# A change to a kernel

A Trainium2 kernel in raw Bass. Each change is traced through the code before it is run; then its result is given, and at the end why.

## The inputs

From the reference program:

~~~python
kernel_name = 'mk_vit_tower_d1_tok_img512_r4_8607b3'
~~~

The reference program's inputs, by name, type and shape:

~~~text
x: float32 [128, 3, 64, 64]
L0_tok_w: float32 [128, 768]
L0_tok_b: float32 [128]
L0_attn_qkv_w: float32 [384, 128]
L0_attn_proj_w: float32 [128, 128]
L0_attn_proj_b: float32 [128]
L0_ffn_router_w: float32 [128, 8]
L0_ffn_router_b: float32 [8]
L0_ffn_Wi: float32 [8, 128, 512]
L0_ffn_Wh: float32 [8, 128, 512]
L0_ffn_b: float32 [8, 512]
L0_ffn_Wo: float32 [8, 128, 128]
L0_ffn_bo: float32 [8, 128]
~~~

## The kernel

This version passes the check below. Parts that the changes do not touch are left out, as marked.

~~~python
from contextlib import ExitStack
import concourse.bass as bass
from concourse import mybir
ALU = mybir.AluOpType
ACT = mybir.ActivationFunctionType
AX_X = mybir.AxisListType.X
F32 = mybir.dt.float32
F16 = mybir.dt.float16
I32 = mybir.dt.int32
P = 128
IMAGES = 128
PATCHES = 16
TOKENS = IMAGES * PATCHES
KCH = 6
DH = 16
EXPERTS, TOPK = 8, 2
GATES = 4 * P
ROW_TILES = 4
SUPER = ROW_TILES * P
NSUPER = TOKENS // SUPER
TILES = NSUPER * ROW_TILES
STREAMS = 2
ROUNDS = NSUPER // STREAMS
# ... lines 24 to 26 left out
LINKS = 72
BIG = 3.0e38
TINY = 2.0 ** -100
W_TOP = 16.0
SUM_SCALE = 2.0 ** -10
EXPONENT = 0x7F800000
# ... lines 33 to 38 stand in the diff
BODIES = IMAGES // UNROLL
C_IDENT = 0
C_BAND = 128
C_OWN = 160
C_RANK = 166
C_COLS = 174
def vit_moe_lstm_kernel(nc, patches, tok_w, tok_b, qkv_w, proj_w, proj_b, router_w, router_b,
                        w_in, w_hid, gate_b, w_out, out_b, consts, out):
    with ExitStack() as ctx:
        def sb(name, shape, dt=F32):
            return ctx.enter_context(nc.sbuf_tensor(name, shape, dt))
        def sem(name):
            return ctx.enter_context(nc.semaphore(name))
# ... lines 52 to 59 stand in the diff
        tokb = sb("tokb", [P, 1])
        qkvw = sb("qkvw", [P, 3, P])
# ... lines 62 to 66 left out
        w16 = sb("w16", [P, EXPERTS, 4, GATES], F16)
        sums = sb("sums", [P, 2, EXPERTS])
# ... lines 69 to 75 stand in the diff
        sizes = {"pt": KCH * SUPER, "hT": SUPER, "h1": SUPER, "xn": SUPER, "xnT": SUPER, "qT": SUPER,
                 "kx": 2 * SUPER, "vt": SUPER, "s_a": SUPER, "s_b": SUPER, "s_e": SUPER, "s_p": SUPER,
                 "axT": 2 * SUPER, "oT": SUPER}
        work = sb("work", [P, sum(sizes.values())])
        B = []
        for flat in (work[:, :], mix[:, :, :].rearrange("p e n -> p (e n)")):
            at, one = 0, {}
# ... lines 83 to 95 left out
        logits = sb("logits", [P, TILES, EXPERTS])
        rt = sb("rt", [P, 8, TILES])
        xm = sb("xm", [P, 2, 2, SEQ], F16)
        h16 = sb("h16", [P, 2, 2, SEQ], F16)
        hc = sb("hc", [P, SEQ])
        base = mix[:, :, :].rearrange("p e n -> p (e n)")[:, sum(sizes.values()):sum(sizes.values()) + EXPERTS * GATES]
        base = base.rearrange("p (e n) -> p e n", e=EXPERTS)
# ... lines 103 to 126 stand in the diff
            heads = quads[z][:, :, 0:256].rearrange("p j (t h q) -> p h j t q", t=ROW_TILES, h=2)
            return ([heads[:, h] for h in range(2)],
# ... lines 129 to 133 left out
        def _(sp):
# ... lines 135 to 148 left out
            sp.dma_start(rb_sb[:, :], router_b.partition_broadcast(P)).then_inc(S["w_small_in"], 16)
            sp.dma_start(w32[:, :, 0, :], w_in.rearrange("e p n -> p e n")).then_inc(S["w_in_in"], 16)
            sp.dma_start(base, w_in[:, BIAS_ROW, :].partition_broadcast(P)).then_inc(S["w_in_in"], 16)
            sp.dma_start(w32[:, :, 1, :], w_hid.rearrange("e p n -> p e n")).then_inc(S["w_hid_in"], 16)
            for z in range(STREAMS):
# ... lines 154 to 160 stand in the diff
                src = scr_m[2 * n:2 * n + 2, :, :].rearrange("s k b -> (s k b)")
                sp.dma_start(mst[:, half, :], src.partition_broadcast(P)).then_inc(pair["m_in"][half], 16)
            def load_weights(n, half):
                src = scr_c[2 * n:2 * n + 2, :, :].rearrange("s k b -> (s k b)")
                sp.dma_start(cst_s[:, half, :], src.partition_broadcast(P)).then_inc(pair["c_in"][half], 16)
            def store_tile(t):
                sp.wait_ge(S["y_ready"], t + 1)
# ... lines 168 to 191 stand in the diff
                        sp.wait_ge(pair["hc_done"][1], s + 2)
                        load_weights(n, half)
# ... lines 194 to 199 left out
        def _(pe):
            def tiles(z, bank):
                return [quads[z][:, bank, t * P:(t + 1) * P] for t in range(ROW_TILES)]
# ... lines 203 to 217 left out
                                  start=c == 0, stop=c == KCH - 1)
                m.then_inc(pair["embedded"][z], 1)
# ... lines 220 to 230 stand in the diff
                    turn_rows(z, 1, [B[z]["hT"][:, t * P:(t + 1) * P] for t in range(ROW_TILES)], "h1_tr")
                warm_up(0, 3, 4)
# ... lines 233 to 243 left out
                for z in range(STREAMS):
# ... lines 245 to 248 left out
                    for t in range(ROW_TILES):
                        for c in range(4):
                            for j in range(4):
                                tok = slice(t * P + 32 * j, t * P + 32 * j + 32)
                                m = pe.matmul(quads[z][32 * j:32 * j + 32, c, t * 64:(t + 1) * 64],
# ... lines 254 to 261 stand in the diff
                if last:
                    warm_up(1, 3, KCH)
# ... lines 264 to 283 left out
                    m.then_inc(pair["proj_ready"][z], 1)
# ... lines 285 to 322 stand in the diff
                    if n == 0:
# ... lines 324 to 330 left out
                if n == 2:
                    m.then_inc(pair["gates_ready"][g], 1)
            def turn(g, s):
                pe.wait_ge(pair["row_ready"][g], s + 1)
# ... lines 335 to 377 stand in the diff
                if s + 2 < IMAGES:
                    from_inputs(0, s + 2, 1 - par, (0,))
# ... lines 380 to 383 left out
        def _(act):
# ... lines 385 to 402 left out
            def weights_high(first, count):
                act.wait_ge(S["scale_ready"], 1)
# ... lines 405 to 418 stand in the diff
                    own_head(z, B[z]["kx"][:, 1, :], quads[z][:, 1, :], 1).then_inc(pair["kx_ready"][z], 1)
                for z in range(STREAMS):
                    act.wait_ge(pair["scores_ready"][z], i + 1)
                    s_all = quads[z][:, :, 0:256].rearrange("p c (r i k) -> p c r i k", i=2, k=PATCHES)
                    for n, dst in enumerate(("s_b", "s_e")):
                        ins = own_head(z, B[z][dst].rearrange("p (c r k) -> p c r k", c=4, k=PATCHES),
                                       s_all[:, :, :, n, :], n + 2)
                    ins.then_inc(pair["split_ready"][z], 1)
                for w in range(2):
# ... lines 428 to 435 stand in the diff
                        ins = own_head(z, B[z]["ax"].rearrange("p (r k) -> p r k", k=32)
                                       [:, :, n * PATCHES:(n + 1) * PATCHES],
                                       B[z]["s_p"].rearrange("p (r k) -> p r k", k=PATCHES), n + 2)
                    ins.then_inc(pair["ax_ready"][z], 1)
                if not last:
                    embedding(1, i + 1)
                for z in range(STREAMS):
# ... lines 443 to 451 stand in the diff
                    act.activation(h2[:, bass.ds((i * STREAMS + z) * ROW_TILES, ROW_TILES), :], B[z]["h1"], ACT.Copy)
                for z in range(STREAMS):
                    copy(z, i, "xn2_tr", B[z]["xnT"], 1, "xn2T_ready")
                    act.wait_ge(pair["xn2T_ready"][z], i + 1)
                    act.activation(xT[:, 0, bass.ds((i * STREAMS + z) * SUPER, SUPER)], B[z]["xnT"], ACT.Copy
# ... lines 457 to 469 stand in the diff
                    act.wait_ge(pair["gates_ready"][g], s + 1)
                act.activation(gt[:, g, gates], gate_bank[g][par][:, gates], ACT.Tanh, scale=unscaled
                               ).then_inc(pair[ready][g], 1)
            def cell_tanh(g, s):
                act.wait_ge(pair["c_ready"][g], s + 1)
                act.activation(thc[:, g, :], gt[:, g, 4 * P:5 * P], ACT.Tanh, scale=0.5
                               ).then_inc(pair["thc_ready"][g], 1)
            def state_high(g, s):
                act.wait_ge(pair["tr_ready"][g], s + 1)
                act.activation(h16[:, s % 2, 0, g * HALF:(g + 1) * HALF], turned[g][:, 0:P], ACT.Copy
                               ).then_inc(pair["h_ready"][g], 1)
# ... lines 481 to 486 stand in the diff
                gate_tanh(0, s, par, O, "o_ready")
# ... lines 488 to 490 left out
                gate_tanh(1, s, par, IFG, "ifg_ready")
                if not end:
# ... lines 493 to 498 stand in the diff
            dve.wait_ge(S["w_small_in"], 16 * 6)
            def weights_power():
                dve.wait_ge(S["sums_ready"], 1)
                top, power, inverse = (scl[:, n:n + 1] for n in range(3))
                dve.tensor_reduce(top, sums[:, 1, :], AX_X, ALU.max).then_inc(S["power_done"], 1)
# ... lines 504 to 513 left out
                dve.tensor_scalar(scale, inverse, W_TOP, None, ALU.mult).then_inc(S["scale_ready"], 1)
            def weights_low(first, count):
                for e in range(first, first + count):
                    dve.wait_ge(S["scale_ready"], 1)
                    dve.wait_ge(S["high_ready"], e + 1)
# ... lines 519 to 524 stand in the diff
                    if before[z] is not None:
                        done, per_round, n = before[z]
                        dve.wait_ge(done, i * per_round + n)
                    if after is not None:
                        dve.wait_ge(pair[after][z], i * times[0] + times[1])
                    ins = op(z)
# ... lines 531 to 553 left out
                def stt(out, a, s1, b, op0, op1):
# ... lines 555 to 561 stand in the diff
                            dve.wait_ge(pair["h2_ready"][z], i + 1)
                        else:
                            dve.wait_ge(pair[after][z], i + 1)
                        for t in range(ROW_TILES):
                            count[0] += 1
                            dve.bn_stats(bn[:, z, t, :], rows(z, t)).then_inc(S["dve_done"], 1)
                        before[z] = (S["dve_done"], LINKS, count[0])
# ... lines 569 to 588 stand in the diff
                            dve.wait_ge(pair[copied][z], i + 1)
                        for t in range(ROW_TILES):
                            ins = ts(B[z]["xn"][:, t, :], B[z]["h1"][:, t, :], st[:, z, 0, t:t + 1],
                                     st[:, z, 4, t:t + 1], ALU.subtract, ALU.mult)
                            if t % 2 == 1:
                                ins.then_inc(pair[ready][z], 1)
                        before[z] = (pair[ready][z], 2, 2)
                def keys(a):
                    return a.rearrange("p (r k) -> p r k", k=PATCHES)
                def per_row(z, n):
# ... lines 599 to 612 stand in the diff
                    one(z, lambda z: tt(keys(B[z]["s_b"]), keys(B[z]["s_a"]), band, ALU.add))
# ... lines 614 to 619 left out
                for w in range(2):
# ... lines 621 to 623 left out
                    dst = "s_p" if w == 0 else "s_e"
# ... lines 625 to 627 left out
                            shift(z, 1)
# ... lines 629 to 637 stand in the diff
                    ins.then_inc(pair["oT_ready"][z], 1)
# ... lines 639 to 699 stand in the diff
                                         in0=gt[:, g, 0:2 * P].rearrange("p (a u) -> p a u", u=P), scalar=1.0,
                                         in1=gt[:, g, 2 * P:].rearrange("p (a u) -> p a u", a=2)[:, :, 0:P],
                                         op0=ALU.add, op1=ALU.mult).then_inc(pair["prod_ready"][g], 1)
# ... lines 703 to 707 left out
            def cols(g):
                return slice(g * HALF, (g + 1) * HALF)
# ... lines 710 to 717 left out
            def weighted_state(g, s):
                half, in_half = s // 2 % 2, s % 2
                dve.wait_ge(pair["c_in"][half], (s // 4 + 1) * 16)
                if s == IMAGES - 1:
                    dve.wait_ge(pair["tr_ready"][g], s + 1)
                dve.wait_ge(pair["mixed"][g], s + 1)
# ... lines 724 to 747 stand in the diff
                state_row(0, s)
# ... lines 749 to 760 left out
                    state_low(1, s)
# ... lines 762 to 774 stand in the diff
                pool.memset(h16[:, :, 1, g * HALF:(g + 1) * HALF], 0.0).then_inc(pair["low_ready"][g], 1)
            for par in range(2):
                pool.memset(xm[:, par, 0, :], 2.0).then_inc(S["ones_ready"], 1)
                pool.memset(xm[:, par, 1, :], 0.0).then_inc(S["ones_ready"], 1)
# ... lines 779 to 785 left out
            for e in range(EXPERTS):
                cell_gate = w32[:, e, :, 2 * P:3 * P]
                pool.tensor_scalar(cell_gate, cell_gate, 2.0, None, ALU.mult).then_inc(S["cell_ready"], 1)
            pool.wait_ge(S["w_out_in"], 32)
            pool.tensor_scalar(bo2[:, :], bo2[:, :], 2.0, None, ALU.mult).then_inc(S["ones_ready"], 1)
# ... lines 791 to 796 stand in the diff
                at = s % (2 * UNROLL) * PATCHES
                pool.tensor_tensor(ring[:, 4 * g:4 * g + 4, at:at + PATCHES], by_choice[:, :, 0, :],
                                   by_choice[:, :, 1, :], ALU.add).then_inc(pair["mixed"][g], 1)
# ... lines 800 to 818 left out
    for n, scale in enumerate((DH ** -0.5, 1.0, 0.5)):
# ... lines 820 to 852 left out
~~~

## The check

Each version is built for the chip and then run in the instruction-level simulator with its race detector on. The run must end, and the outputs must be finite and agree with the reference within bounds. A version can fail by a data race, a semaphore race, a deadlock, NaN or inf, wrong values, a read of memory that it has not written, or a refusal by the build. The simulator fills memory that was never written with NaN and refuses most reads of bytes that still belong to an earlier tile.

## Change 1, to the kernel above

~~~diff
--- before.py
+++ after.py
@@ -33,6 +33,9 @@
 TWICE_BIAS = float(254 << 23)
 IN_HI, IN_LO, HID_HI, HID_LO = range(4)
 BIAS_ROW = P - 1
+TABLES = {2: 22, 3: 28}
+ROUTE_EXP = 13
+LATE_BIAS = 8
 SEQ = EXPERTS * TOPK * PATCHES
 HALF = SEQ // 2
 UNROLL = P // PATCHES
@@ -52,8 +55,9 @@
         quads = [ctx.enter_context(nc.psum_tensor(f"quad{z}", [P, 4, 512], F32)) for z in range(2)]
         gate_bank = [[quads[0][:, 2 * g + par, :] for par in range(2)] for g in range(2)]
         turned = [quads[1][:, g, :] for g in range(2)]
+        router_bank = [quads[1][:, 2 + z, 0:ROW_TILES * EXPERTS] for z in range(2)]
         y_bank = [quads[1][:, 2 + n, 0:P] for n in range(2)]
-        bias_bank = [quads[1][:, n, :] for n in range(NSUPER)]
+        bias_bank = [quads[0][:, 3, :], quads[0][:, 0, :]]
         cst = sb("cst", [P, C_COLS])
         ident = cst[:, C_IDENT:C_IDENT + P]
         tokw = sb("tokw", [P, KCH, P])
@@ -69,7 +73,7 @@
         scl = sb("scl", [P, 5])
         scale, unscale = scl[:, 3:4], scl[:, 4:5]
         wo = sb("wo", [P, EXPERTS, P])
-        bo2 = sb("bo2", [2 * EXPERTS, P])
+        bo2 = sb("bo2", [P, P])
         h2 = sb("h2", [P, TILES, P])
         xT = sb("xT", [P, 2, TOKENS], F16)
         mix = sb("mix", [P, EXPERTS, TOKENS])
@@ -103,24 +107,27 @@
         ring = mix[:, :, :].rearrange("p e n -> p (e n)")[:, 0:2 * EXPERTS * P].rearrange("p (e n) -> p e n", e=EXPERTS)
         gt = work[:, 0:12 * P].rearrange("p (g n) -> p g n", g=2)
         prod = work[:, 12 * P:16 * P].rearrange("p (g n) -> p g n", g=2)
-        cst_s = work[:, 16 * P:16 * P + 4 * SEQ].rearrange("p (h n) -> p h n", h=2)
-        h_row = work[:, 25 * P:27 * P].rearrange("p (g n) -> p g n", g=2)
-        thc = work[:, 29 * P:31 * P].rearrange("p (g n) -> p g n", g=2)
-        mst = work[:, 31 * P:35 * P].bitcast(F16).rearrange("p (h n) -> p h n", h=2)
-        ck = work[:, 35 * P:39 * P].rearrange("p (t n) -> p t n", t=TILES)
-        ckT = work[0:2 * SEQ // PATCHES, 39 * P:55 * P]
-        maskT = work[0:2 * SEQ // PATCHES, 55 * P:63 * P].bitcast(F16)
-        lg = work[:, 63 * P:68 * P].rearrange("p (n t e) -> p n t e", n=5, t=TILES)
+        h_row = work[:, 16 * P:18 * P].rearrange("p (g n) -> p g n", g=2)
+        thc = work[:, 18 * P:20 * P].rearrange("p (g n) -> p g n", g=2)
+        bias_sb = work[:, 0:2 * SUPER].rearrange("p (n c) -> p n c", n=2)
+        upper = mix[:, :, :].rearrange("p e n -> p (e n)")[:, sum(sizes.values()):]
+        ck = upper[:, 0:4 * P].rearrange("p (t n) -> p t n", t=TILES)
+        ckT_all = upper[:, 4 * P:20 * P]
+        ckT = ckT_all[0:2 * SEQ // PATCHES, :]
+        maskT = upper[0:2 * SEQ // PATCHES, 20 * P:28 * P].bitcast(F16)
+        mst = upper[:, 28 * P:32 * P].bitcast(F16).rearrange("p (h n) -> p h n", h=2)
+        cst_s = upper[:, 32 * P:32 * P + 4 * SEQ].rearrange("p (h n) -> p h n", h=2)
+        lg = upper[:, 40 * P:40 * P + 3 * TILES // ROUNDS * EXPERTS].rearrange("p (n t e) -> p n t e", n=3, e=EXPERTS)
         scr_c = nc.dram_tensor("scr_c", [IMAGES, 16, PATCHES], F32).ap()
         scr_m = nc.dram_tensor("scr_m", [IMAGES, 16, PATCHES], F16).ap()
         names = """const_in tok_w_in w_small_in w_out_in w_in_in w_hid_in bias_in diff_ready
             cell_ready sum_ready sums_ready power_done scale_ready high_ready w_low ones_ready dve_done routed gap_ready gexp_ready ck_ready zeroed xT_ready
-            xm_ready bias_psum bias_added y_psum y_ready y_out""".split()
+            xm_ready bias_cleared ckT_cleared bias_psum bias_copied bias_added y_psum y_ready y_out""".split()
         S = {n: sem(n) for n in names}
         names = """patches_in patches_first embedded hT_ready h1_tr h1_ready xn_ready xn_tr xnT_ready qkv_ready
             q_copied v_copied kx_ready scores_ready split_ready shifted exp_ready p_ready ax_ready axT_ready
             heads_ready half_ready oT_ready proj_ready h2_ready xn2_ready xn2_tr xn2T_ready xT_hi xT_lo router_ready ck_tr
-            ckT_ready scr_stored m_in c_in gates_ready ifg_ready o_ready prod_ready c_ready tr_ready thc_ready
+            ckT_ready maskT_ready c_stored m_stored m_in c_in gates_ready ifg_ready o_ready prod_ready c_ready tr_ready thc_ready
             row_ready h_ready low_ready hc_done mixed""".split()
         pair = {n: [sem(f"{n}{z}") for z in range(2)] for n in names}
         def head_parts(z):
@@ -154,7 +161,8 @@
                 sp.wait_ge(pair["embedded"][z], 1)
                 load_patches(z, 1)
             sp.dma_start(wo[:, :, :], w_out.rearrange("e p n -> p e n")).then_inc(S["w_out_in"], 16)
-            sp.dma_start(bo2[:, :], out_b).then_inc(S["w_out_in"], 16)
+            sp.wait_ge(S["bias_cleared"], 1)
+            sp.dma_start(bo2[0:2 * EXPERTS, :], out_b).then_inc(S["w_out_in"], 16)
             sp.wait_ge(S["diff_ready"], EXPERTS)
             sp.dma_start(w32[BIAS_ROW:P, :, 0, :], gate_b.unsqueeze(0)).then_inc(S["bias_in"], 16)
             def load_masks(n, half):
@@ -168,24 +176,28 @@
                 sp.dma_start(out_v[:, t:t + 1, :], h2[:, t:t + 1, :]).then_inc(S["y_out"], 16)
             def store_routing(n):
                 z, window = n % STREAMS, slice(n * SUPER, (n + 1) * SUPER)
-                sp.wait_ge(pair["ckT_ready"][z], n // STREAMS + 1)
-                for scr, src in ((scr_m, maskT[16:32, window]), (scr_c, ckT[0:16, window])):
-                    sp.dma_start(scr[bass.ds(n * 32, 32), :, :].rearrange("s k b -> k s b"),
-                                 src.rearrange("k (s b) -> k s b", b=PATCHES)).then_inc(pair["scr_stored"][z], 16)
+                for ready, scr, src, stored in (("ckT_ready", scr_c, ckT[0:16, window], "c_stored"),
+                                                ("maskT_ready", scr_m, maskT[16:32, window], "m_stored")):
+                    sp.wait_ge(pair[ready][z], n // STREAMS + 1)
+                    sp.dma_start(scr[n * 32:(n + 1) * 32, :, :].rearrange("s k b -> k s b"),
+                                 src.rearrange("k (s b) -> k s b", b=PATCHES)).then_inc(pair[stored][z], 16)
             store_routing(0)
             store_routing(1)
-            sp.wait_ge(pair["scr_stored"][0], 32)
+            sp.wait_ge(pair["m_stored"][0], 16)
             for half in range(2):
                 load_masks(half, half)
+            sp.wait_ge(pair["c_stored"][0], 16)
             for half in range(2):
                 load_weights(half, half)
-            store_routing(2)
-            store_routing(3)
-            for z in range(STREAMS):
-                sp.wait_ge(pair["scr_stored"][z], 32 * ROUNDS)
             for t in range(BODIES):
                 for s in range(t * UNROLL, (t + 1) * UNROLL, 2):
                     n, half = s // 2 + 2, s // 2 % 2
+                    if s in (TABLES[2] + 4, TABLES[3] + 4):
+                        store_routing(2 + (s == TABLES[3] + 4))
+                    if n < IMAGES // 2 and n % 16 == 0:
+                        z, stored = n // 16 % STREAMS, n // 16 // STREAMS + 1
+                        sp.wait_ge(pair["c_stored"][z], stored * 16)
+                        sp.wait_ge(pair["m_stored"][z], stored * 16)
                     if n < IMAGES // 2:
                         sp.wait_ge(S["xm_ready"], s + 2)
                         load_masks(n, half)
@@ -220,11 +232,27 @@
             def warm_up(z, bank, times):
                 for _ in range(times):
                     pe.matmul(quads[z][:, bank, :], tokw[:, 0, :], tokw[:, 1:5, :], start=True, stop=True)
+            def turn_routing(n, dst):
+                for t in range(ROW_TILES):
+                    m = pe.transpose(dst[:, t * P:(t + 1) * P], ck[:, n * ROW_TILES + t, :], ident)
+                m.then_inc(pair["ck_tr"][n % STREAMS], 1)
             pe.wait_ge(S["tok_w_in"], 16)
             for z in range(STREAMS):
                 embed(z, 0)
             pe.wait_ge(S["w_small_in"], 16 * 6)
             pe.wait_ge(S["const_in"], 16)
+            def gates(g, par):
+                return gate_bank[g][par]
+            def from_inputs(g, s, par, passes=range(3), alone=False):
+                pe.wait_ge(S["xm_ready"], s + 1)
+                for n in passes:
+                    part, w = ((0, IN_HI), (0, IN_LO), (1, IN_HI))[n]
+                    for q in range(4):
+                        e = 4 * g + q
+                        m = pe.matmul(gates(g, par)[32 * q:32 * q + 32], xm[:, par, part, 32 * e:32 * e + 32],
+                                      w16[:, e, w, :], start=n == 0, stop=alone and n == 2)
+                if alone:
+                    m.then_inc(pair["gates_ready"][g], 1)
             def attention(i, last):
                 for z in range(STREAMS):
                     pe.wait_ge(pair["hT_ready"][z], i + 1)
@@ -254,8 +282,21 @@
                                               qT[32 * c:32 * c + 32, tok], kx[32 * c:32 * c + 32, :, tok],
                                               start=True, stop=True)
                     m.then_inc(pair["scores_ready"][z], 1)
-                if not last:
-                    pe.wait_ge(pair["split_ready"][0], i + 1)
+                pe.wait_ge(pair["split_ready"][0], i + 1)
+                if last:
+                    pe.wait_ge(S["ck_ready"], 1)
+                    for n in range(2):
+                        turn_routing(n, quads[0][0:4 * EXPERTS, 1 + n, :])
+                    pe.wait_ge(S["w_out_in"], 32)
+                    pe.wait_ge(S["ones_ready"], 4 + 1)
+                    for n in range(2):
+                        pe.wait_ge(pair["ckT_ready"][n], 1)
+                        for t in range(n * ROW_TILES, (n + 1) * ROW_TILES):
+                            m = pe.matmul(bias_bank[n][:, t % ROW_TILES * P:(t % ROW_TILES + 1) * P],
+                                          ckT[0:2 * EXPERTS, t * P:(t + 1) * P], bo2[0:2 * EXPERTS, :],
+                                          start=True, stop=True)
+                        m.then_inc(S["bias_psum"], 1)
+                else:
                     embed(0, i + 1)
                 pe.wait_ge(pair["split_ready"][1], i + 1)
                 pe.wait_ge(pair["exp_ready"][0], i * 2 + 2)
@@ -285,38 +326,20 @@
                 warm_up(0, 3, 4)
                 for z in range(STREAMS):
                     turn_normed(z, 1, i, "xn2_ready", "xn2_tr")
+                if last:
+                    pe.wait_ge(S["high_ready"], EXPERTS)
+                    pe.wait_ge(S["w_low"], EXPERTS)
+                    pe.wait_ge(S["ones_ready"], 4 + 1)
+                    for g in range(2):
+                        from_inputs(g, 0, 0, alone=True)
                 for z in range(STREAMS):
                     pe.wait_ge(pair["xn2T_ready"][z], i + 1)
                     for t in range(ROW_TILES):
-                        m = pe.matmul(quads[z][:, 2, t * EXPERTS:(t + 1) * EXPERTS],
+                        m = pe.matmul(router_bank[z][:, t * EXPERTS:(t + 1) * EXPERTS],
                                       B[z]["xnT"][:, t * P:(t + 1) * P], rw_sb[:, :], start=True, stop=True)
                     m.then_inc(pair["router_ready"][z], 1)
             for i in range(ROUNDS):
                 attention(i, i == ROUNDS - 1)
-            pe.wait_ge(S["ck_ready"], 1)
-            for n in range(NSUPER):
-                z, bank = n % STREAMS, 2 + n // STREAMS
-                for t in range(ROW_TILES):
-                    m = pe.transpose(tiles(z, bank)[t][0:4 * EXPERTS, :], ck[:, n * ROW_TILES + t, :], ident)
-                m.then_inc(pair["ck_tr"][z], 1)
-            pe.wait_ge(S["ones_ready"], 4 + 1)
-            for n in range(NSUPER):
-                pe.wait_ge(pair["ckT_ready"][n % STREAMS], n // STREAMS + 1)
-                for t in range(ROW_TILES):
-                    at = (n * ROW_TILES + t) * P
-                    m = pe.matmul(bias_bank[n][:, t * P:(t + 1) * P], ckT[0:2 * EXPERTS, at:at + P], bo2[:, :],
-                                  start=True, stop=True)
-                m.then_inc(S["bias_psum"], 1)
-            def gates(g, par):
-                return gate_bank[g][par]
-            def from_inputs(g, s, par, passes=range(3)):
-                pe.wait_ge(S["xm_ready"], s + 1)
-                for n in passes:
-                    part, w = ((0, IN_HI), (0, IN_LO), (1, IN_HI))[n]
-                    for q in range(4):
-                        e = 4 * g + q
-                        pe.matmul(gates(g, par)[32 * q:32 * q + 32], xm[:, par, part, 32 * e:32 * e + 32],
-                                  w16[:, e, w, :], start=n == 0, stop=False)
             def from_hidden(g, s, par, passes=range(3)):
                 for n in passes:
                     part, w = ((0, HID_HI), (0, HID_LO), (1, HID_HI))[n]
@@ -335,43 +358,42 @@
                 if s > 0:
                     pe.wait_ge(pair["hc_done"][g], s)
                 pe.transpose(turned[g][:, 0:P], h_row[:, g, :], ident).then_inc(pair["tr_ready"][g], 1)
-            pe.wait_ge(S["ones_ready"], 4 + 1)
-            pe.wait_ge(S["high_ready"], EXPERTS)
-            pe.wait_ge(S["w_low"], EXPERTS)
-            pe.wait_ge(S["zeroed"], 1)
-            for g in range(2):
-                pe.wait_ge(pair["mixed"][g], 1)
-            for z in range(STREAMS):
-                pe.wait_ge(pair["ckT_ready"][z], ROUNDS)
+            def output_bias(t):
+                pe.wait_ge(S["y_ready"], t - 1)
+                pe.matmul(y_bank[t % 2], ckT_all[:, t * P:(t + 1) * P], bo2[:, :], start=True, stop=False)
             def output(t, e):
                 half = t % 2
                 if e % 4 == 0:
                     pe.wait_ge(pair["mixed"][e // 4], t * UNROLL + (UNROLL + 1))
-                if e == 0:
-                    if t < 2:
-                        pe.wait_ge(S["bias_added"], NSUPER)
-                    else:
-                        pe.wait_ge(S["y_ready"], t - 1)
+                if e == 0 and 2 <= t < LATE_BIAS:
+                    pe.wait_ge(S["y_ready"], t - 1)
+                    for z in range(STREAMS):
+                        pe.wait_ge(pair["maskT_ready"][z], 1 + (t > 2 + z))
                 m = pe.matmul(y_bank[half], ring[:, e, half * P:(half + 1) * P], wo[:, e, :],
-                              start=e == 0, stop=e == EXPERTS - 1)
+                              start=e == 0 and t < LATE_BIAS, stop=e == EXPERTS - 1)
                 if e == EXPERTS - 1:
                     m.then_inc(S["y_psum"], 1)
-            from_inputs(0, 0, 0, (0,))
-            for s in range(-1, IMAGES):
+            from_inputs(0, 1, 1, (0,))
+            for g in range(2):
+                pe.wait_ge(pair["mixed"][g], 1)
+            for s in range(IMAGES):
                 par = (s + 1) % 2
-                if s == 0:
-                    pe.wait_ge(S["bias_added"], 2)
-                if s >= 0:
-                    turn(0, s)
+                turn(0, s)
                 if s + 1 < IMAGES:
                     from_inputs(0, s + 1, par, (1, 2))
                     from_hidden(0, s + 1, par)
                     from_inputs(1, s + 1, par, (0, 1))
-                if s >= 0:
-                    turn(1, s)
+                turn(1, s)
                 if s > UNROLL:
                     t, e = (s - UNROLL - 1) // UNROLL, (s - UNROLL - 1) % UNROLL
                     output(t, e)
+                if s % UNROLL == 5 and s // UNROLL >= LATE_BIAS:
+                    output_bias(s // UNROLL)
+                for n in (2, 3):
+                    if s == TABLES[n]:
+                        pe.wait_ge(S["ck_ready"], 2)
+                        pe.wait_ge(S["y_ready"], n - 1)
+                        turn_routing(n, quads[1][0:4 * EXPERTS, n, :])
                 if s + 1 < IMAGES:
                     from_inputs(1, s + 1, par, (2,))
                     from_hidden(1, s + 1, par)
@@ -405,14 +427,29 @@
                 for e in range(first, first + count):
                     act.activation(w16[:, e, 0::2, :], w32[:, e, :, :], ACT.Identity, scale=scale
                                    ).then_inc(S["high_ready"], 1)
+            def gap_exp(i):
+                tiles = slice(i * TILES // ROUNDS, (i + 1) * TILES // ROUNDS)
+                act.wait_ge(S["gap_ready"], i + 1)
+                act.activation(rt[:, 7, tiles], rt[:, 6, tiles], ACT.Exp).then_inc(S["gexp_ready"], 1)
+            def copy_weights(n, src):
+                act.wait_ge(S["ckT_cleared"], 1)
+                act.wait_ge(pair["ck_tr"][n % STREAMS], n // STREAMS + 1)
+                act.activation(ckT[:, n * SUPER:(n + 1) * SUPER], src, ACT.Copy
+                               ).then_inc(pair["ckT_ready"][n % STREAMS], 1)
+            def copy_masks(n, src):
+                act.activation(maskT[0:32, n * SUPER:(n + 1) * SUPER], src, ACT.Copy, scale=2.0
+                               ).then_inc(pair["maskT_ready"][n % STREAMS], 1)
             def attention(i, last):
                 for z in range(STREAMS):
                     act.wait_ge(S["dve_done"], i * LINKS + (z + 1) * ROW_TILES)
                     copy(z, i, "h1_tr", B[z]["h1_f"], 1, "h1_ready")
                 if last:
-                    weights_high(0, 6)
+                    weights_high(0, 3)
+                    gap_exp(0)
                 for z in range(STREAMS):
                     copy(z, i, "xn_tr", B[z]["xnT"], 2, "xnT_ready")
+                if last:
+                    weights_high(3, 3)
                 for z in range(STREAMS):
                     act.wait_ge(pair["qkv_ready"][z], i + 1)
                     own_head(z, B[z]["kx"][:, 0, :], quads[z][:, 1, :], 0)
@@ -428,8 +465,17 @@
                     for z in range(STREAMS):
                         act.wait_ge(pair["shifted"][z], i * 2 + (w + 1))
                         act.activation(B[z]["s_e"], B[z]["s_b"], ACT.Exp).then_inc(pair["exp_ready"][z], 1)
+                        if last and w == 0 and z == 0:
+                            for n in range(2):
+                                copy_weights(n, quads[0][0:4 * EXPERTS, 1 + n, :])
+                                copy_masks(n, quads[0][0:4 * EXPERTS, 1 + n, :])
                     if w == 0 and not last:
                         embedding(0, i + 1)
+                    if w == 0 and last:
+                        weights_high(6, 2)
+                        for n in range(2):
+                            act.wait_ge(S["bias_psum"], n + 1)
+                            act.activation(bias_sb[:, n, :], bias_bank[n], ACT.Copy).then_inc(S["bias_copied"], 1)
                 for z in range(STREAMS):
                     act.wait_ge(pair["p_ready"][z], i + 1)
                     for n in range(2):
@@ -443,9 +489,7 @@
                     heads, own = head_parts(z)
                     act.wait_ge(pair["heads_ready"][z], i + 1)
                     own_head(z, own, heads[0], 4).then_inc(pair["half_ready"][z], 1)
-                if last:
-                    weights_high(6, 2)
-                else:
+                if not last:
                     weights_sum()
                 for z in range(STREAMS):
                     act.wait_ge(pair["h2_ready"][z], i + 1)
@@ -457,13 +501,6 @@
                                    ).then_inc(pair["xT_hi"][z], 1)
             for i in range(ROUNDS):
                 attention(i, i == ROUNDS - 1)
-            act.wait_ge(S["gap_ready"], 1)
-            act.activation(rt[:, 7, :], rt[:, 6, :], ACT.Exp).then_inc(S["gexp_ready"], 1)
-            for n in range(NSUPER):
-                z, bank, window = n % STREAMS, 2 + n // STREAMS, slice(n * SUPER, (n + 1) * SUPER)
-                act.wait_ge(pair["ck_tr"][z], n // STREAMS + 1)
-                act.activation(maskT[0:32, window], quads[z][0:32, bank, :], ACT.Copy, scale=2.0)
-                act.activation(ckT[:, window], quads[z][0:32, bank, :], ACT.Copy).then_inc(pair["ckT_ready"][z], 1)
             unscaled = act.alloc_register("unscaled")
             def gate_tanh(g, s, par, gates, ready):
                 if ready == "ifg_ready":
@@ -481,6 +518,7 @@
             IFG, O = slice(0, 3 * P), slice(3 * P, 4 * P)
             act.wait_ge(S["power_done"], 5)
             act.reg_load(unscaled, unscale.bitcast(I32)[0:1, :])
+            act.wait_ge(S["bias_added"], 2)
             for s in range(IMAGES):
                 par, end = s % 2, s == IMAGES - 1
                 gate_tanh(0, s, par, IFG, "ifg_ready")
@@ -493,6 +531,13 @@
                     state_high(0, s)
                 gate_tanh(1, s, par, O, "o_ready")
                 cell_tanh(1, s)
+                if s == ROUTE_EXP:
+                    gap_exp(1)
+                for n in (2, 3):
+                    if s == TABLES[n] + 1:
+                        copy_weights(n, quads[1][0:4 * EXPERTS, n, :])
+                    if s == TABLES[n] + 2:
+                        copy_masks(n, quads[1][0:4 * EXPERTS, n, :])
         @block.vector
         def _(dve):
             dve.wait_ge(S["const_in"], 16)
@@ -519,6 +564,74 @@
                     dve.scalar_tensor_tensor(out=w16[:, e, 1::2, :], in0=w32[:, e, :, :], scalar=scale,
                                              in1=w16[:, e, 0::2, :], op0=ALU.mult, op1=ALU.subtract
                                              ).then_inc(S["w_low"], 1)
+            def masked_input(s):
+                par, half, in_half = s % 2, s // 2 % 2, s % 2
+                dve.wait_ge(pair["m_in"][half], (s // 4 + 1) * 16)
+                x_s = xT[0:BIAS_ROW, :, s * PATCHES:(s + 1) * PATCHES].unsqueeze(2).to_broadcast(
+                    [BIAS_ROW, 2, 16, PATCHES])
+                m_s = mst[0:BIAS_ROW, half, in_half * SEQ:(in_half + 1) * SEQ].unsqueeze(1).to_broadcast(
+                    [BIAS_ROW, 2, SEQ])
+                dve.tensor_tensor(xm[0:BIAS_ROW, par, :, :].rearrange("p a (k b) -> p a k b", b=PATCHES), x_s,
+                                  m_s.rearrange("p a (k b) -> p a k b", b=PATCHES), ALU.mult
+                                  ).then_inc(S["xm_ready"], 1)
+            linked = [0]
+            def link(ins):
+                linked[0] += 1
+                ins.then_inc(S["routed"], 1)
+            def linked_done():
+                dve.wait_ge(S["routed"], linked[0])
+            def routing(i):
+                SCORE, REST, EQUAL = range(3)
+                tiles = slice(i * TILES // ROUNDS, (i + 1) * TILES // ROUNDS)
+                shape = [P, TILES // ROUNDS, EXPERTS]
+                rank = cst[:, C_RANK:C_RANK + EXPERTS].unsqueeze(1).to_broadcast(shape)
+                def cols(n):
+                    return rt[:, n, tiles].unsqueeze(2).to_broadcast(shape)
+                def choice(k, rows):
+                    return ck[:, tiles, rows:rows + 16].rearrange("p t (e k) -> p t e k", k=2)[:, :, :, k]
+                dve.wait_ge(S["dve_done"], (i + 1) * LINKS)
+                dve.wait_ge(S["diff_ready"], EXPERTS)
+                for n, src in enumerate((logits[:, tiles, :], lg[:, REST])):
+                    linked_done()
+                    link(dve.tensor_reduce(rt[:, n, tiles], src, AX_X, ALU.max))
+                    yield
+                    linked_done()
+                    link(dve.tensor_tensor(lg[:, EQUAL], src, cols(n), ALU.is_equal))
+                    yield
+                    linked_done()
+                    link(dve.tensor_tensor(lg[:, SCORE], lg[:, EQUAL], rank, ALU.mult))
+                    yield
+                    linked_done()
+                    link(dve.tensor_reduce(rt[:, 2, tiles], lg[:, SCORE], AX_X, ALU.max))
+                    yield
+                    linked_done()
+                    link(dve.tensor_tensor(choice(n, 16), lg[:, SCORE], cols(2), ALU.is_equal))
+                    yield
+                    if n == 0:
+                        linked_done()
+                        link(dve.scalar_tensor_tensor(out=lg[:, REST], in0=choice(0, 16), scalar=-BIG,
+                                                      in1=logits[:, tiles, :], op0=ALU.mult, op1=ALU.add))
+                        yield
+                dve.tensor_tensor(rt[:, 6, tiles], rt[:, 1, tiles], rt[:, 0, tiles], ALU.subtract
+                                  ).then_inc(S["gap_ready"], 1)
+                yield
+                dve.wait_ge(S["gexp_ready"], i + 1)
+                link(dve.tensor_scalar(rt[:, 3, tiles], rt[:, 7, tiles], 1.0, None, ALU.add))
+                yield
+                linked_done()
+                link(dve.reciprocal(rt[:, 4, tiles], rt[:, 3, tiles]))
+                yield
+                linked_done()
+                link(dve.tensor_tensor(rt[:, 5, tiles], rt[:, 7, tiles], rt[:, 4, tiles], ALU.mult))
+                yield
+                linked_done()
+                link(dve.scalar_tensor_tensor(out=choice(0, 0), in0=choice(0, 16), scalar=0.5, in1=cols(4),
+                                              op0=ALU.mult, op1=ALU.mult))
+                yield
+                dve.scalar_tensor_tensor(out=choice(1, 0), in0=choice(1, 16), scalar=0.5, in1=cols(5),
+                                         op0=ALU.mult, op1=ALU.mult).then_inc(S["ck_ready"], 1)
+                yield
+            first, second = routing(0), routing(1)
             def attention(i, last):
                 count, before = [0], [None, None]
                 def one(z, op, after=None, times=(1, 1), ready=None):
@@ -555,7 +668,7 @@
                     return dve.scalar_tensor_tensor(out=out, in0=a, scalar=s1, in1=b, op0=op0, op1=op1)
                 def small(z, n, width=ROW_TILES):
                     return st[:, z, n, 0:width]
-                def layernorm(rows, after, ready, src_op=None, copied=None):
+                def layernorm(rows, after, ready, src_op=None, copied=None, beside=iter(())):
                     for z in range(STREAMS):
                         if src_op is not None:
                             one(z, src_op, after, ready="h2_ready")
@@ -569,20 +682,32 @@
                     even, odd, m2 = bn[:, :, :, 1], bn[:, :, :, 4], (bn[:, :, :, 2], bn[:, :, :, 5])
                     total, delta, var, y, t = (st[:, :, n, 0:ROW_TILES] for n in (0, 1, 3, 4, 5))
                     joint(lambda: tt(delta, even, odd, ALU.subtract))
+                    next(beside, None)
                     joint(lambda: tt(var, *m2, ALU.add), False)
                     joint(lambda: tt(total, even, odd, ALU.add), False)
                     joint(lambda: stt(delta, delta, 0.25 * P, delta, ALU.mult, ALU.mult))
+                    next(beside, None)
                     joint(lambda: ts(total, total, 0.5, None, ALU.mult), False)
                     joint(lambda: stt(var, delta, P * LN_EPS, var, ALU.add, ALU.add))
+                    next(beside, None)
                     joint(lambda: ts(sti[:, :, :], var.bitcast(I32), 1, None, ALU.logical_shift_right))
+                    next(beside, None)
                     joint(lambda: ts(y.bitcast(I32), sti[:, :, :], -1.0, RSQRT_GUESS, ALU.mult, ALU.add))
+                    next(beside, None)
                     joint(lambda: stt(t, y, -0.5 * RSTD_SCALE, y, ALU.mult, ALU.mult))
+                    next(beside, None)
                     joint(lambda: tt(t, t, var, ALU.mult))
+                    next(beside, None)
                     joint(lambda: stt(y, t, 1.5 * RSTD_SCALE, y, ALU.add, ALU.mult))
+                    next(beside, None)
                     joint(lambda: stt(t, y, RSTD_SCALE ** -2, y, ALU.mult, ALU.mult))
+                    next(beside, None)
                     joint(lambda: tt(t, t, var, ALU.mult))
+                    next(beside, None)
                     joint(lambda: stt(t, t, -10.0 / 3.0, t, ALU.add, ALU.mult))
+                    next(beside, None)
                     joint(lambda: stt(y, t, 5.0, y, ALU.add, ALU.mult))
+                    next(beside, None)
                     dve.wait_ge(S["dve_done"], i * LINKS + count[0])
                     for z in range(STREAMS):
                         if copied is not None:
@@ -599,14 +724,20 @@
                     return small(z, n, 32).unsqueeze(2).to_broadcast([P, 32, PATCHES])
                 def own_col(n):
                     return cst[:, C_OWN + n:C_OWN + n + 1]
-                layernorm(lambda z, t: quads[z][:, 1, t * P:(t + 1) * P], "h1_tr", "xn_ready", copied="h1_ready")
+                layernorm(lambda z, t: quads[z][:, 1, t * P:(t + 1) * P], "h1_tr", "xn_ready", copied="h1_ready",
+                          beside=first if last else iter(()))
                 both(lambda z: tt(B[z]["h1"], B[z]["h1"], projb[:, :].unsqueeze(1).to_broadcast([P, ROW_TILES, P]),
                                   ALU.add))
                 if last:
-                    weights_low(0, 3)
+                    for e in range(4):
+                        weights_low(e, 1)
+                        next(first)
                 for z in range(STREAMS):
                     one(z, lambda z: dve.tensor_copy(B[z]["qT"], quads[z][:, 0, :]), "qkv_ready", ready="q_copied")
                     one(z, lambda z: dve.tensor_copy(B[z]["vt_f"], quads[z][:, 3, :]), ready="v_copied")
+                    if last:
+                        weights_low(4 + z, 1)
+                        next(first, None)
                 def shift(z, w):
                     band = cst[:, C_BAND + w * PATCHES:C_BAND + (w + 1) * PATCHES] \
                         .unsqueeze(1).to_broadcast([P, 32, PATCHES])
@@ -629,9 +760,11 @@
                 both(lambda z: tt(B[z]["s_p"], B[z]["s_p"], B[z]["s_e"], ALU.add), ready="p_ready")
                 both(lambda z: dve.transpose(B[z]["axT"], B[z]["ax"]), "ax_ready", ready="axT_ready")
                 if last:
-                    weights_low(3, 1)
+                    weights_low(6, 1)
                 for z in range(STREAMS):
                     heads, own = head_parts(z)
+                    if last and z == 1:
+                        weights_low(7, 1)
                     dve.wait_ge(pair["half_ready"][z], i + 1)
                     for j in range(4):
                         ins = stt(own[:, j], heads[1][:, j], own_col(5), own[:, j], ALU.mult, ALU.add)
@@ -639,61 +772,24 @@
                     before[z] = (pair["oT_ready"][z], 1, 1)
                 layernorm(lambda z, t: B[z]["h1"][:, t, :], "proj_ready", "xn2_ready",
                           lambda z: tt(B[z]["h1_f"], B[z]["h1_f"], quads[z][:, 0, :], ALU.add))
-                if not last:
+                if last:
+                    dve.wait_ge(S["ones_ready"], 4)
+                    masked_input(0)
+                    masked_input(1)
+                else:
                     weights_power()
                 for_all = lambda z: slice((i * STREAMS + z) * SUPER, (i * STREAMS + z + 1) * SUPER)
                 both(lambda z: tt(xT[:, 1, for_all(z)], B[z]["xnT"], xT[:, 0, for_all(z)], ALU.subtract), "xT_hi",
                      ready="xT_lo")
                 both(lambda z: tt(logits[:, bass.ds((i * STREAMS + z) * ROW_TILES, ROW_TILES)],
-                                  quads[z][:, 2, 0:32].rearrange("p (t e) -> p t e", e=EXPERTS),
+                                  router_bank[z].rearrange("p (t e) -> p t e", e=EXPERTS),
                                   rb_sb[:, :].unsqueeze(1).to_broadcast([P, ROW_TILES, EXPERTS]), ALU.add),
                      "router_ready")
                 assert last or count[0] == LINKS, count[0]
-            SCORE, FIRST, SECOND, REST, EQUAL = range(5)
             for i in range(ROUNDS):
                 attention(i, i == ROUNDS - 1)
-            chained = [0]
-            def chain(ins):
-                chained[0] += 1
-                ins.then_inc(S["routed"], 1)
-                dve.wait_ge(S["routed"], chained[0])
-            def cols(n):
-                return rt[:, n, :].unsqueeze(2).to_broadcast([P, TILES, EXPERTS])
-            rank = cst[:, C_RANK:C_RANK + EXPERTS].unsqueeze(1).to_broadcast([P, TILES, EXPERTS])
-            dve.wait_ge(S["dve_done"], ROUNDS * LINKS)
-            for n, (src, hot) in enumerate(((logits[:, :, :], FIRST), (lg[:, REST], SECOND))):
-                chain(dve.tensor_reduce(rt[:, n, :], src, AX_X, ALU.max))
-                chain(dve.tensor_tensor(lg[:, EQUAL], src, cols(n), ALU.is_equal))
-                chain(dve.tensor_tensor(lg[:, SCORE], lg[:, EQUAL], rank, ALU.mult))
-                chain(dve.tensor_reduce(rt[:, 2, :], lg[:, SCORE], AX_X, ALU.max))
-                chain(dve.tensor_tensor(lg[:, hot], lg[:, SCORE], cols(2), ALU.is_equal))
-                if n == 0:
-                    chain(dve.scalar_tensor_tensor(out=lg[:, REST], in0=lg[:, FIRST], scalar=-BIG,
-                                                   in1=logits[:, :, :], op0=ALU.mult, op1=ALU.add))
-            dve.tensor_tensor(rt[:, 6, :], rt[:, 1, :], rt[:, 0, :], ALU.subtract).then_inc(S["gap_ready"], 1)
-            def choice(k, rows):
-                return ck[:, :, rows:rows + 16].rearrange("p t (e k) -> p t e k", k=2)[:, :, :, k]
-            for k, hot in enumerate((FIRST, SECOND)):
-                chain(dve.tensor_copy(choice(k, 16), lg[:, hot]))
-            dve.wait_ge(S["gexp_ready"], 1)
-            chain(dve.tensor_scalar(rt[:, 3, :], rt[:, 7, :], 1.0, None, ALU.add))
-            chain(dve.reciprocal(rt[:, 4, :], rt[:, 3, :]))
-            chain(dve.tensor_tensor(rt[:, 5, :], rt[:, 7, :], rt[:, 4, :], ALU.mult))
-            for k, hot in enumerate((FIRST, SECOND)):
-                chain(dve.scalar_tensor_tensor(out=choice(k, 0), in0=lg[:, hot], scalar=0.5, in1=cols(4 + k),
-                                               op0=ALU.mult, op1=ALU.mult))
-            dve.sem_inc(S["ck_ready"])
-            weights_low(4, 4)
-            for z in range(STREAMS):
-                dve.wait_ge(pair["xT_lo"][z], ROUNDS)
-            dve.memset(gt[:, :, 4 * P:], 0.0).then_inc(S["zeroed"], 1)
             dve.wait_ge(S["zeroed"], 1)
-            def add_biases(n):
-                dve.wait_ge(S["bias_psum"], n + 1)
-                rows = h2[:, n * ROW_TILES:(n + 1) * ROW_TILES, :].rearrange("p t c -> p (t c)")
-                dve.tensor_tensor(rows, bias_bank[n], rows, ALU.add).then_inc(S["bias_added"], 1)
-            for n in range(2):
-                add_biases(n)
+            dve.wait_ge(S["bias_added"], 2)
             def products(g, s):
                 dve.wait_ge(pair["ifg_ready"][g], s + 1)
                 dve.scalar_tensor_tensor(out=prod[:, g, :].rearrange("p (a u) -> p a u", u=P),
@@ -724,24 +820,10 @@
                 dve.tensor_tensor(hc[:, cols(g)], turned[g][:, 0:P],
                                   cst_s[:, half, in_half * SEQ + g * HALF:in_half * SEQ + (g + 1) * HALF],
                                   ALU.mult).then_inc(pair["hc_done"][g], 1)
-            def masked_input(s):
-                par, half, in_half = s % 2, s // 2 % 2, s % 2
-                dve.wait_ge(pair["m_in"][half], (s // 4 + 1) * 16)
-                x_s = xT[0:BIAS_ROW, :, s * PATCHES:(s + 1) * PATCHES].unsqueeze(2).to_broadcast(
-                    [BIAS_ROW, 2, 16, PATCHES])
-                m_s = mst[0:BIAS_ROW, half, in_half * SEQ:(in_half + 1) * SEQ].unsqueeze(1).to_broadcast(
-                    [BIAS_ROW, 2, SEQ])
-                dve.tensor_tensor(xm[0:BIAS_ROW, par, :, :].rearrange("p a (k b) -> p a k b", b=PATCHES), x_s,
-                                  m_s.rearrange("p a (k b) -> p a k b", b=PATCHES), ALU.mult
-                                  ).then_inc(S["xm_ready"], 1)
-            dve.wait_ge(S["ones_ready"], 4)
-            masked_input(0)
-            masked_input(1)
             products(0, 0)
             cell(0, 0)
             def add_output(t):
                 dve.wait_ge(S["y_psum"], t + 1)
-                dve.wait_ge(S["bias_added"], NSUPER)
                 dve.tensor_tensor(h2[:, t, :], y_bank[t % 2], h2[:, t, :], ALU.add).then_inc(S["y_ready"], 1)
             for s in range(IMAGES):
                 end = s == IMAGES - 1
@@ -762,13 +844,14 @@
                 weighted_state(0, s)
                 if s % UNROLL == 0 and s >= 2 * UNROLL:
                     add_output(s // UNROLL - 2)
-                if s in (1, 2):
-                    add_biases(s + 1)
+                if 1 <= s < ROUTE_EXP or s >= ROUTE_EXP + 2:
+                    next(second, None)
             weighted_state(1, IMAGES - 1)
             for t in range(BODIES - 2, BODIES):
                 add_output(t)
         @block.gpsimd
         def _(pool):
+            pool.memset(bo2[:, :], 0.0).then_inc(S["bias_cleared"], 1)
             for g in range(2):
                 pool.memset(hc[:, g * HALF:(g + 1) * HALF], 0.0).then_inc(pair["mixed"][g], 1)
                 pool.memset(h16[:, :, 0, g * HALF:(g + 1) * HALF], 0.0).then_inc(pair["h_ready"][g], 1)
@@ -791,6 +874,13 @@
             pool.wait_ge(S["sum_ready"], EXPERTS)
             pool.partition_all_reduce(sums[:, 1, :], sums[:, 0, :], P, bass.bass_isa.ReduceOp.max
                                       ).then_inc(S["sums_ready"], 1)
+            pool.memset(ckT_all, 0.0).then_inc(S["ckT_cleared"], 1)
+            for n in range(2):
+                pool.wait_ge(S["bias_copied"], n + 1)
+                rows = h2[:, n * ROW_TILES:(n + 1) * ROW_TILES, :].rearrange("p t c -> p (t c)")
+                pool.tensor_tensor(rows, rows, bias_sb[:, n, :], ALU.add).then_inc(S["bias_added"], 1)
+            pool.wait_ge(S["bias_added"], 2)
+            pool.memset(gt[:, :, 4 * P:], 0.0).then_inc(S["zeroed"], 1)
             def mixed_state(g, s):
                 pool.wait_ge(pair["hc_done"][g], s + 1)
                 by_choice = hc[:, g * HALF:(g + 1) * HALF].rearrange("p (e k b) -> p e k b", k=2, b=PATCHES)
~~~

### Trace

1. Hunks in order:
- Constants TABLES, ROUTE_EXP, LATE_BIAS.
- `router_bank` in quads[1] banks 2 and 3; `bias_bank` in quads[0] banks 3 and 0.
- `bo2` grows to 128 rows.
- ck, ckT_all, maskT, mst, cst_s and lg move to `upper` in mix; `bias_sb` overlays gt; new semaphores.
- SP: guarded bo2 load, split stores, late stores 2 and 3.
- PE: routing transposes and biases inside the last attention, first gates `alone`, new output and `output_bias`.
- ACT: `gap_exp`, `copy_weights`, `copy_masks`, bias copies.
- DVE: routing as two generators, masked_input moved, add_biases removed.
- Pool: bo2 clear, ckT clear, bias add, cell zeroing.

2. Layout. Sizes sum to 21 × 512 = 10752 columns = 84P; mix has 128P, so `upper` has 44P. ck 0–4P, ckT 4–20P, maskT 20–28P, mst 28–32P, cst_s 32–40P (4·SEQ = 1024), lg 40P plus 3·8·8 = 192. All fit and are disjoint. `base` covers upper 0–32P. Could ck overwrite base while it is needed? Routing waits `S["diff_ready"], EXPERTS`, SP waits the same earlier, and the pool clear follows the weight sums. The base consumer's lines are left out; its semaphore is the one waited on.

3. Work overlay. gt 0–12P, prod to 16P, h_row to 18P, thc to 20P: all inside pt (24P), dead after round 1's embedding. bias_sb occupies 0–8P, overlapping gt's g=0 and part of g=1. ACT waits `bias_added` 2 before any gate_tanh; pool zeroes the cells after its own wait for 2. DVE waits `zeroed`. Closed.

4. Generator count. Routing yields 6 (n=0), 5 (n=1), gap (12th), then five more: 17. Layernorm 1 has twelve `next(beside, None)` calls, so it ends at the gap. Four `next(first)` give 13–16, the z=0 call gives 17 with ck_ready, and z=1 exhausts it. Step 13 waits gexp 1; ACT runs gap_exp(0) before the xn copies, so nothing circles. For `second`: s=1..12 issue 12 steps, ACT exponentiates at s=13, and s=15..19 finish. PE waits ck_ready 2 at s=22. Closed.

5. Does ck_ready cover the preceding choice(0,0) write, whose own link is not waited on? The Trainium skill gives VectorE's queue as strict FIFO, and the kernel already signals only the later of paired writes in layernorm's `t % 2 == 1`. Inputs of the final op are from steps 11 and 15, and step 16's linked_done covers both. Closed.

6. Weights. ACT gives high_ready 3, then 6 after the xn copies, then 8 after the w=0 exponentials. DVE requests 1–4 after layernorm, 5 and 6 in the q/v copies, 7 and 8 at the heads. No request precedes work that ACT needs from DVE. No cycle.

7. Last attention PSUM. After split_ready[0], all quads[0] score banks have been read. Transposes fill banks 1 and 2; biases fill 3 and 0. ACT copies weights and masks after the first exp of z=0, then bias_psum. PE's next quads[0] work stands behind `exp_ready[0]` at i*2+2, an ACT instruction after all these copies. Each bank has a different user at every moment. ACT waits ck_tr, PE waits ckT_ready: successive, not circular.

8. First gates. PE waits xm_ready 1; DVE issues masked_input(0) after layernorm 2. m_in needs store_routing, whose ACT copies occurred earlier. Gate banks quads[0] 0 and 2: proj was read by DVE before xn2_ready, and heads before proj. The `alone` increment gives gates_ready 1; the loop's from_hidden gives s+2 onwards. h starts at zero, so omitting hidden passes for s=0 is value-neutral.
Is removal of the xT_lo wait harmful? The logits `both` following xT_lo shows the usual before-chain: its predecessor's semaphore is waited on. The chain setter is partly left out, but round 0's xT precedes round 1's whole chain. Closed on the printed lines.

9. router_bank moved into quads[1] for both streams. Router matmuls come after both turn_normed calls, so z=1's heads and proj have been read. Round 1 overwrites only after DVE's layernorm, which follows the logits on the same engine. Closed.

10. Late routing tables. At s=22, `y_ready` 1 means tile 0 left bank 2; tile 1 is in bank 3. ACT copies at s=23 and 24. output(2,0) comes at s=25 into bank 2 and waits maskT_ready[0] ≥ 1+(2>2) = 1. Question: does that miss the second copy, which would be 2? PE's output follows turn(1,25), which waits row_ready[1] 26. That row is built from cell_tanh(1,25), and ACT issues it after copy_masks(2), at the end of s=24. ACT is strict FIFO, so the copy is ordered before (state_row's thc wait itself is left out). For n=3: s=28 waits y_ready 2, copies at s=29 and 30, output(3,0) at s=33 likewise. The explicit waits reach 2 at t=3 and t=4.

11. output_bias. First at s=69, t=8: y_ready 7, given by add_output(6) at DVE s=64. output(7) uses bank 3 meanwhile. output(8,0) at s=73 accumulates with start=False. Last, s=125 gives t=15 with y_ready 14, from s=120. ckT rows 32–127 were cleared before ACT's copies; bo2 rows 16–127 are zero, so mask rows contribute nothing. Tiles 0–7 get their bias from pool, once each. No tile gets it twice.

12. DRAM. SP waits c_stored/m_stored 16 for n=0; n=16 (s=28) waits stream 1 at 16, and store 3 is issued later at s=32. Store 2 at s=26 comes after stream 0's wait. n=32 (s=60) and n=48 wait 32. No increment can satisfy a wrong wait.

13. bo2: pool memset, `bias_cleared`, DMA into rows 0:16, pool doubling after w_out_in 32, PE after ones_ready 5. Pool operands are SBUF only. The SP wait on bias_cleared is on pool's first instruction.

14. Weighing: no certain fault emerges. The riskiest access is output(2,0) over bank 2 with its weak mask wait; `pe.wait_ge(pair["row_ready"][g], s + 1)` orders it behind ACT's copy. Residual risk is in the left-out waits. The forecast is a pass.

Verdict before the run: it passes the check (chance of passing: 77 in 100).

### Result

The version passed the check. It also gave the right result on a Trainium2 chip.

## Why change 1 passed

A near version failed with a data race:

~~~text
RaceCondition: Single-core race (core 0)
WRITE(work) without proper synchronization with prior op READ(work) which is Pool instruction #38, but this WRITE is only synchronized with Pool instructions through #36.
Prior Instruction I-14865 :  PL TensorTensor wait:S[bias_copied]>=1 out=[dt.float32@h2_set:[[2048, 128], [1, 512]]] in=[dt.float32@h2_set:[[2048, 128], [1, 512]], dt.float32@work_set:[[10752, 128], [1, 512]]] op=AluOpType.add  update:S[bias_added]++1
[cut]
~~~

From that version to this one:

~~~diff
--- before.py
+++ after.py
@@ -519,4 +519,5 @@
             act.wait_ge(S["power_done"], 5)
             act.reg_load(unscaled, unscale.bitcast(I32)[0:1, :])
+            act.wait_ge(S["bias_added"], 2)
             for s in range(IMAGES):
                 par, end = s % 2, s == IMAGES - 1
~~~

The easiest place to break is the overlay of `bias_sb = work[:, 0:2 * SUPER]` on `gt = work[:, 0:12 * P]`. `bias_sb` takes 1024 columns (8P). They cover the whole 6P of `gt` for g=0 and the first 2P for g=1.

ACT fills `bias_sb`, and Pool reads it in `pool.tensor_tensor(rows, rows, bias_sb[:, n, :], ALU.add)`. ACT's first `gate_tanh` then writes the same columns. Its `gates_ready` wait comes from PE, whose printed waits do not depend on Pool's bias adds.

`act.wait_ge(S["bias_added"], 2)` closes this: both adds must complete, so both reads are over, before any tanh writes `gt`. Pool's own wait for 2 does the same for its cell memset.

The near version differs only by lacking ACT's line. Its message names I-14865, a Pool add waiting for `bias_copied` 1, hence n=0, reading 512 columns of `work` as Pool instruction #38. The write is ordered only through #36. The writer is cut off; it is likely ACT's first `IFG` tanh for g=0, since columns 0:3P lie inside that read.

The rule comes from the message: a write needs an order after an earlier read by another engine. The Trainium skill agrees that engines are synchronized only through semaphores.

The trace in hindsight. The forecast was right. Step 3 decided it: it found the overlap of `bias_sb` with `gt` and quoted ACT's wait for `bias_added` 2. Step 14 ranked `output(2,0)` as the riskiest access instead; the near version's run points to step 3's place.

Step 6 is false in "No request precedes work that ACT needs from DVE". Requests 1 to 6 precede DVE's shifts, which ACT awaits through `shifted`. No cycle forms because ACT issues six `weights_high` results before its first such wait.

Step 5 rests on FIFO issue to cover completion of the earlier `choice(0, 0)` write. Steps 2, 8 and 10 lean partly on left-out lines. The passing run settles these doubts for the check, and the chip run gave right results.

To carry over. When a temporary buffer is laid over memory that a later phase writes, check that each later writer's engine waits for the completion of the temporary's last reader; a wait on another engine does not serve it unless that engine in turn orders the write.
